# A change to a kernel

A Trainium2 kernel in raw Bass. Each change is traced through the code before it is run; then its result is given, and at the end why.

## The inputs

From the reference program:

~~~python
kernel_name = 'mk_decoder_preln_d2_seqx_r4_7cac3d'
~~~

The reference program's inputs, by name, type and shape:

~~~text
x: float32 [2, 1024, 256]
ctx_1024: float32 [2, 77, 256]
fside_BxSxS2_0: float32 [2, 1024, 77]
L0_attn_in_proj_w: float32 [1024, 256]
L0_attn_conv_w: float32 [512, 1, 4]
L0_attn_conv_b: float32 [512]
L0_attn_x_proj_w: float32 [48, 512]
L0_attn_dt_proj_w: float32 [512, 16]
L0_attn_dt_proj_b: float32 [512]
L0_attn_A_log: float32 [512, 16]
L0_attn_D: float32 [512]
L0_attn_out_proj_w: float32 [256, 512]
L0_xattn_Wq: float32 [256, 256]
L0_xattn_bq: float32 [256]
L0_xattn_Wk: float32 [256, 256]
L0_xattn_bk: float32 [256]
L0_xattn_Wv: float32 [256, 256]
L0_xattn_bv: float32 [256]
L0_xattn_Wo: float32 [256, 256]
L0_xattn_bo: float32 [256]
L0_xattn_distance_scaling: float32 []
L0_ffn_wg: float32 [256, 8]
L0_ffn_w1: float32 [8, 256, 1024]
L0_ffn_w2: float32 [8, 1024, 256]
L1_attn_ln1_g: float32 [256]
L1_attn_ln1_b: float32 [256]
L1_attn_ln2_g: float32 [256]
L1_attn_ln2_b: float32 [256]
L1_attn_ln3_g: float32 [256]
L1_attn_ln3_b: float32 [256]
L1_attn_w_pot: float32 [256, 2]
L1_attn_b_pot: float32 [2]
L1_attn_w_bk: float32 [2, 256]
L1_attn_b_bk: float32 [256]
L1_attn_w_qkv: float32 [256, 1536]
L1_attn_b_qkv: float32 [1536]
L1_attn_w_out: float32 [512, 256]
L1_attn_b_out: float32 [256]
L1_attn_w_ff1: float32 [256, 1024]
L1_attn_b_ff1: float32 [1024]
L1_attn_w_ff2: float32 [1024, 256]
L1_attn_b_ff2: float32 [256]
L1_xattn_Wq: float32 [256, 256]
L1_xattn_bq: float32 [256]
L1_xattn_Wk: float32 [256, 256]
L1_xattn_bk: float32 [256]
L1_xattn_Wv: float32 [256, 256]
L1_xattn_bv: float32 [256]
L1_xattn_Wo: float32 [256, 256]
L1_xattn_bo: float32 [256]
L1_ffn_gate_w: float32 [8, 256]
L1_ffn_w1: float32 [8, 1024, 256]
L1_ffn_w2: float32 [8, 256, 1024]
L1_ffn_w3: float32 [8, 1024, 256]
~~~

## The kernel

This version passes the check below. Parts that the changes do not touch are left out, as marked.

~~~python
from contextlib import ExitStack
import concourse.bass as bass
from concourse import mybir
from concourse.bass import ds
ALU = mybir.AluOpType
ACT = mybir.ActivationFunctionType
F32 = mybir.dt.float32
BF16 = mybir.dt.bfloat16
F32R = mybir.dt.float32r
U32 = mybir.dt.uint32
AX_X = mybir.AxisListType.X
P = 128
B, S, D = 2, 1024, 256
T = B * S
NT = T // P
TB = S // P
KD = D // P
# ... lines 18 to 20 left out
        self.eng, self.sem, self.n, self.base, self.k = eng, sem, 0, None, 0
# ... lines 22 to 36 left out
        self.base, self.k, self.per = i * per + self.n, 0, per
    def leave(self, trips):
        assert self.k == self.per, (self.k, self.per)
        self.base, self.n = None, self.n + trips * self.per
class LayerNorm:
    def __init__(self, g, ctx, name, src, dst, dstT, banks, gain=None, bias=None, split=None, stats=None, arrived=None):
        nc = g.nc
        self.g, self.src, self.dst, self.dstT, self.banks = g, src, dst, dstT, banks
        self.gain, self.bias, self.split = gain, bias, split
        sem = g.semaphores(name + "_")
        self.chain, self.var_ready, self.std_ready = sem("chain"), sem("var_ready"), sem("std_ready")
        self.xn_ready, self.tp_ready, self.xt_ready = sem("xn_ready"), sem("tp_ready"), sem("xt_ready")
        self.hi_ready, self.lo_ready = sem("hi_ready"), sem("lo_ready")
        if split:
            self.hi, self.lo = split
        sb = lambda n, s: ctx.enter_context(nc.sbuf_tensor(f"{name}_{n}", s, F32))
# ... lines 53 to 59 left out
        ch = Chain(dve, self.chain)
# ... lines 61 to 80 left out
    def dve_low(self, dve, t):
        dve.wait_ge(self.hi_ready, t + 1)
        n = slice(t * P, (t + 1) * P)
        dve.tensor_tensor(self.lo[:, :, n], self.bank_view(t), self.hi[:, :, n].bitcast(F32), ALU.subtract).then_inc(self.lo_ready, 1)
    def bank_view(self, t):
        return self.banks[t % len(self.banks)][:, 0:D].rearrange("p (k n) -> p k n", k=KD)
    def act(self, act):
        self.act_std(act)
        self.act_transposed(act)
    def act_std(self, act):
        act.wait_ge(self.var_ready, 1)
        act.activation(self.std[:, :], self.mv[:, :, 1], ACT.Sqrt, bias=self.g.eps[:, 0:1]).then_inc(self.std_ready, 1)
    def act_transposed(self, act):
# ... lines 94 to 121 stand in the diff
    return pe.matmul(out, al, bh, start=False, stop=last)
class G:
    def __init__(self, nc):
        self.nc, self.made = nc, []
# ... lines 126 to 139 left out
def same_place(nc, name, shape, dtype):
    with nc.sbuf_tensor(name, shape, dtype) as t:
        return t
def setup(g, ctx, a):
    nc = g.nc
    sb = lambda n, s, dt=F32: ctx.enter_context(nc.sbuf_tensor(n, s, dt))
    g.X = sb("X", [P, NT, D])
    g.XTr = same_place(nc, "XTr", [P, KD, T], F32R)
    g.XT = sb("XT", [P, KD, T])
    g.ident = sb("ident", [P, P])
    g.upper = sb("upper", [P, P])
    g.ones = sb("ones", [P, P])
# ... lines 152 to 154 left out
    g.PS = [g.ps[:, i, :] for i in range(8)]
    const_chain = g.semaphores("s_")("const_chain")
    g.x_loaded = [nc.alloc_semaphore(name=f"x_loaded{j}") for j in range(NT // 4)]
    with nc.Block() as block:
# ... lines 159 to 163 left out
        def _(pool):
# ... lines 165 to 170 left out
            ch.add(pool.affine_select(out=g.ident[:, :], in_=g.ident[:, :], compare_op=ALU.not_equal, fill=1.0,
                                      base=0, pattern=[[-1, P]], channel_multiplier=1))
            ch(pool.affine_select(out=g.upper[:, :], in_=g.ones[:, :], compare_op=ALU.is_ge, fill=0.0,
                                  base=0, pattern=[[1, P]], channel_multiplier=-1))
DI, NS, DC, R = 512, 16, 4, 16
# ... lines 176 to 179 left out
TC = W // P
NU = NS * CI
UR, HR, YR, AR, CR = 2, 8, 8, 6, 2
LAG = 5
# ... lines 184 to 187 left out
def mamba(g, a):
    nc = g.nc
    PS = g.PS
    with ExitStack() as ctx:
        sb = lambda n, s, dt=F32: ctx.enter_context(nc.sbuf_tensor(n, s, dt))
        sem = g.semaphores("m_")
# ... lines 194 to 202 left out
        XN = sb("m_XN", [P, TC, D])
# ... lines 204 to 211 left out
        BT = sb("BT", [P, 2, TC, NS])
        ZT = sb("ZT", [P, TC, DI])
        GD = sb("GD", [P, TC, CI, P])
        CB = sb("CB", [P, CR, 4, W])
# ... lines 216 to 224 left out
        rstd_ready, xn_ready = sem("rstd_ready"), sem("xn_ready")
        ones_ready, diag_ready, na_ready = sem("ones_ready"), sem("diag_ready"), sem("na_ready")
        xt_full, xt_ready = sem("xt_full"), sem("xt_ready")
# ... lines 228 to 230 left out
        xp_full, xp_ready, bt_full, bt_ready = sem("xp_full"), sem("xp_ready"), sem("bt_full"), sem("bt_ready")
# ... lines 232 to 724 left out
NH, HD, SK = 16, 16, 77
HALF = NH // 2
HW = HALF * SK
NCH = -(-HW // P)
# ... lines 729 to 733 left out
def attention(g, a, pre, sparse):
    nc = g.nc
    ps, PS = g.ps, g.PS
    with ExitStack() as ctx:
        sb = lambda n, s, dt=F32: ctx.enter_context(nc.sbuf_tensor(pre + n, s, dt))
        sem = g.semaphores(pre)
# ... lines 740 to 752 left out
        zeros = sb("zeros", [P, NCH * P])
        if sparse:
            SC = sb("SC", [P, NT, NH, SK])
# ... lines 756 to 766 left out
        else:
            LB = sb("LB", [P, NT, SK])
            scaling = sb("scaling", [P, 2])
            SC = sb("SC", [P, 2, NH, SK])
# ... lines 771 to 773 left out
        VD = nc.dram_tensor(pre + "values", (B, 2, NCH * P * P), F32).ap()
        loaded, hm, vz = sem("loaded"), sem("hm"), sem("vz")
        ln = LayerNorm(g, ctx, pre + "ln", g.X, XN, g.XT, PS[0:4], stats=g.x_stats)
# ... lines 777 to 796 left out
        with nc.Block() as block:
# ... lines 798 to 1025 left out
            def _(dve):
# ... lines 1027 to 1038 left out
                if sparse:
# ... lines 1040 to 1045 left out
                    def thresholds(half):
                        n = NT * NH // 2
                        R = slice(half * n, (half + 1) * n)
# ... lines 1049 to 1097 left out
                def add_out(i):
                    row = g.X[:, ds(i, 1), :].rearrange("p a (c n) -> p (a c) n", n=P)
# ... lines 1100 to 1162 left out
E = 8
F = 1024
FC = F // P
CAP = T // E
CB = CAP // P
NTE = NT * E
BIG = float(1 << 20)
class Router:
    def __init__(self, g, ctx, pre):
        nc = g.nc
        self.g = g
        sb = lambda n, s, dt=F32: ctx.enter_context(nc.sbuf_tensor(pre + "r_" + n, s, dt))
        sem = g.semaphores(pre + "r_")
        self.sb = sb
        self.wg = sb("wg", [P, KD, E])
        self.L, self.EX, self.A1, self.A2 = (sb(n, [P, NT, E]) for n in ("L", "EX", "A1", "A2"))
        self.TOT, self.CUM, self.first = (sb(n, [P, E, NT]) for n in ("TOT", "CUM", "first"))
        self.OH = sb("OH", [P, NT, E])
        self.PL = sb("PL", [P, NT, E])
        self.e8 = sb("e8", [P, E])
        self.logits_ready, self.exp_in, self.exp_out = sem("logits_ready"), sem("exp_in"), sem("exp_out")
        self.oh_ready, self.count_ready, self.const = sem("oh_ready"), sem("count_ready"), sem("const")
    def pool(self, pool):
        pool.iota(self.e8[:, :], pattern=[[1, E]], base=-E, channel_multiplier=0,
                  allow_small_or_imprecise_dtypes=True).then_inc(self.const, 1)
        pool.memset(self.first[:, :, :], 1.0).then_inc(self.const, 1)
        pool.wait_ge(self.const, 2)
# ... lines 1190 to 1200 stand in the diff
        pe.matmul(self.g.PS[5][:, 0:NTE], self.g.upper[:, :], oh, start=True, stop=True)
        pe.matmul(self.g.PS[6][:, 0:NTE], self.g.ones[:, :], oh, start=True, stop=True).then_inc(self.count_ready, 1)
    def wide(self, x):
        return x.unsqueeze(2).to_broadcast([P, NT, E])
    def row(self, x):
        return x.unsqueeze(1).to_broadcast([P, NT, E])
    def dve_first(self, dve, ch, best, onehot, low):
        ch(dve.tensor_tensor(self.A1[:, :, :], best, self.row(self.e8[:, :]), ALU.mult))
        ch(dve.tensor_reduce(low, self.A1[:, :, :], AX_X, ALU.min))
        ch(dve.tensor_tensor(onehot, self.row(self.e8[:, :]), self.wide(low), ALU.is_equal))
    def dve_places(self, dve, ch):
        dve.sem_inc(self.oh_ready, 1)
        dve.wait_ge(self.count_ready, 1)
        dve.wait_ge(self.const, 3)
        flat = lambda x: x[:, :, :].rearrange("p e t -> p (e t)")
        ch(dve.tensor_copy(self.TOT[:, :, :], self.g.PS[6][:, 0:NTE].rearrange("p (t e) -> p e t", e=E)))
        ch(dve.tensor_tensor_scan(flat(self.CUM), flat(self.first), flat(self.TOT), 0.0, ALU.mult, ALU.add))
        ch(dve.tensor_tensor(self.TOT[:, :, :], self.CUM[:, :, :], self.TOT[:, :, :], ALU.subtract))
        ch(dve.tensor_tensor(self.PL[:, :, :], self.g.PS[5][:, 0:NTE].rearrange("p (t e) -> p t e", e=E),
                             self.TOT[:, :, :].rearrange("p e t -> p t e"), ALU.add))
        ch(dve.tensor_scalar(self.PL[:, :, :], self.PL[:, :, :], 1.0, None, ALU.subtract))
def ffn0(g, a):
    nc, PS = g.nc, g.PS
    with ExitStack() as ctx:
        sb = lambda n, s, dt=F32: ctx.enter_context(nc.sbuf_tensor("f0_" + n, s, dt))
        sem = g.semaphores("f0_")
        WR = 2
        w1, w2 = sb("w1", [P, WR, KD, F]), sb("w2", [P, WR, FC, D])
        XN = sb("XN", [P, NT, D])
        rt = Router(g, ctx, "f0_")
        gate, low, loc, slot, keep, gk, t1 = (sb(n, [P, NT]) for n in ("gate", "low", "loc", "slot", "keep", "gk", "t1"))
        put, get = sb("put", [P, NT], U32), sb("get", [P, NT], U32)
        zeros = sb("zeros", [P, 2 * D])
        DI = sb("DI", [P, 2, CB, D])
        DIT = sb("DIT", [P, 2, 2, KD, CAP], F32R)
# ... lines 1236 to 1238 left out
        EO = sb("EO", [P, 2, CB, D])
        rows_in = nc.dram_tensor("f0_rows_in", (E * CAP, D), F32).ap()
        rows_out = nc.dram_tensor("f0_rows_out", (E * CAP, D), F32).ap()
        ln = LayerNorm(g, ctx, "f0_ln", g.X, XN, g.XT, PS[0:4], stats=g.x_stats)
        chain, wg_loaded = sem("chain"), sem("wg_loaded")
        w_loaded = [sem(f"w_loaded{i}") for i in range(WR)]
        zeroed, cleared = sem("zeroed"), sem("cleared")
        slots_ready, scattered = sem("slots_ready"), sem("scattered")
        di_loaded = [sem(f"di_loaded{i}") for i in range(2)]
        dtp_ready, dit_ready = sem("dtp_ready"), sem("dit_ready")
        h_ready, ht_ready, eo_ready, eo_copied = sem("h_ready"), sem("ht_ready"), sem("eo_ready"), sem("eo_copied")
        stored = [sem(f"stored{i}") for i in range(2)]
        gathered = [sem(f"gathered{i}") for i in range(NT // 4)]
        wh_ready, wl_ready, ditl_ready, hth_ready = sem("wh_ready"), sem("wl_ready"), sem("ditl_ready"), sem("hth_ready")
        added = sem("added")
        with nc.Block() as block:
# ... lines 1255 to 1372 left out
            def _(dve):
# ... lines 1374 to 1377 left out
                lg = PS[4][:, 0:NTE].rearrange("p (t e) -> p t e", e=E)
# ... lines 1379 to 1396 left out
                for e in range(E):
                    for s in range(CB):
                        dve.wait_ge(dit_ready, CB * e + s + 1)
                        rows = slice(s * P, (s + 1) * P)
                        dve.tensor_tensor(DIT[:, 1, e % 2, :, rows], PS[s][:, 0:D].rearrange("p (k n) -> p k n", k=KD),
                                          DIT[:, 0, e % 2, :, rows].bitcast(F32), ALU.subtract).then_inc(ditl_ready, 1)
# ... lines 1403 to 1406 left out
                for t in range(NT):
                    if t % 4 == 0:
                        dve.wait_ge(gathered[t // 4], 16 * 4)
                    dve.scalar_tensor_tensor(g.X[:, t, :], XN[:, t, :], gk[:, t:t + 1], g.X[:, t, :], ALU.mult, ALU.add).then_inc(added, 1)
                    g.keep_stats(dve, g.stats, g.X, added, t)
# ... lines 1412 to 1417 stand in the diff
    with ExitStack() as ctx:
        sb = lambda n, s, dt=F32: ctx.enter_context(nc.sbuf_tensor("f1_" + n, s, dt))
        sem = g.semaphores("f1_")
        WSZ = 2 * KD * F + FC * D
        PART = WSZ // 3
        W = sb("W", [P, 4 * WSZ], F32R)
# ... lines 1424 to 1453 stand in the diff
        stored = [sem(f"stored{i}") for i in range(2)]
        gathered = [sem(f"gathered{i}") for i in range(NT // 4)]
        hi_ready, lo_ready, ditl_ready, htl_ready = sem("hi_ready"), sem("lo_ready"), sem("ditl_ready"), sem("htl_ready")
        added, room_free, out_stored = sem("added"), sem("room_free"), sem("out_stored")
        WPARTS = ("f1_w1", "f1_w3", "f1_w2")
        def high_part(p):
            at = (p // 3 % 2) * 2 * WSZ + p % 3 * PART
            return W[:, at:at + PART]
        def low_part(p):
            at = (p // 3 % 2) * 2 * WSZ + WSZ + p % 3 * PART
            return W[:, at:at + PART]
        with nc.Block() as block:
            @block.sync
            def _(sp):
                sp.dma_start(rt.wg[:, :, :], a["f1_wg"]).then_inc(wg_loaded, 16)
# ... lines 1469 to 1493 stand in the diff
                sp.wait_ge(out_stored, 16 * (NT // 4))
            @block.gpsimd
            def _(pool):
# ... lines 1497 to 1502 stand in the diff
                        pool.dma_start(stage[:, p % 3, :], a[WPARTS[p % 3]][p // 3]).then_inc(w_loaded[p % 3], 16)
                def split(e):
                    for q in range(3):
                        p = 3 * e + q
                        hi, lo = high_part(p), low_part(p)
                        if e == 2:
                            pool.wait_ge(w_first[q], 16 * 3)
                        else:
                            pool.wait_ge(w_loaded[q], 16 * (e - 2))
                        pool.tensor_tensor(hi, stage[:, q, :], zeros[:, 0:1].to_broadcast([P, PART]), ALU.add).then_inc(hi_ready, 1)
                        pool.wait_ge(hi_ready, p + 1)
                        pool.tensor_tensor(lo, stage[:, q, :], hi.bitcast(F32), ALU.subtract).then_inc(lo_ready, 1)
# ... lines 1515 to 1527 stand in the diff
                    pool.wait_ge(eo_ready, last + 1)
# ... lines 1529 to 1554 stand in the diff
                    room = pe.value_load(tabi[0:1, 1, k:k + 1], min_val=0, max_val=2 * WSZ)
                    pe.wait_ge(lo_ready, ex * 3 + 2)
                    pe.wait_ge(ditl_ready, k + 1)
                    for w, ready, used in ((0, h1_ready, sg_ready), (1, h3_ready, hh_ready)):
                        if k >= 1:
                            pe.wait_ge(used, k)
                        for hf in range(2):
                            for kd in range(KD):
                                at = room + (w * KD * F + kd * F + hf * 512)
                                ins = products(pe, PS[2 * w + hf][:, :], DIT[:, 0, k % 2, kd, :], DIT[:, 1, k % 2, kd, :],
# ... lines 1565 to 1587 left out
                pe.sem_inc(eo_ready, 1)
                take_rows(0)
                for k in range(MB + 1):
                    if k >= 1:
                        turn(k - 1)
                    if k + 1 < MB:
                        take_rows(k + 1)
                    if k < MB:
                        now = up(k)
                    if k >= 1:
                        down(k - 1, *before)
# ... lines 1599 to 1618 stand in the diff
                            act.wait_ge(htp_ready, 2 * (k - 1) + hf + 1)
                            act.activation(HT[:, 0, (k - 1) % 2, 4 * hf:4 * hf + 4, :], PS[7 if hf else 4][:, :].rearrange("p (c n) -> p c n", c=4),
                                           ACT.Copy).then_inc(ht_ready, 1)
                    if k + 1 < MB:
                        rows(k + 1)
                    if k < MB:
                        act.wait_ge(h1_ready, k + 1)
# ... lines 1626 to 1654 stand in the diff
                    if banned is not None:
                        ch(dve.tensor_tensor(v3(rt.A1), v3(MK), banned, ALU.mult))
                        ch(dve.tensor_tensor(v3(MK), v3(MK), v3(rt.A1), ALU.subtract))
                    dve.wait_ge(rt.exp_out, q + 1)
# ... lines 1659 to 1707 stand in the diff
                            dve.wait_ge(ht_ready, 2 * (k - 1) + hf + 1)
                            dve.tensor_tensor(HT[:, 1, (k - 1) % 2, 4 * hf:4 * hf + 4, :], PS[7 if hf else 4][:, :].rearrange("p (c n) -> p c n", c=4),
                                              HT[:, 0, (k - 1) % 2, 4 * hf:4 * hf + 4, :].bitcast(F32), ALU.subtract).then_inc(htl_ready, 1)
                    if k + 1 < MB:
                        rows_lo(k + 1)
                    if k < MB:
                        dve.wait_ge(sg_ready, k + 1)
# ... lines 1715 to 1722 stand in the diff
                                dve.wait_ge(added, 8 * j + t % 4 + 1)
                            dve.scalar_tensor_tensor(g.X[:, t, :], GR[:, t, q, :], m[:, t:t + 1], g.X[:, t, :], ALU.mult,
                                                     ALU.add).then_inc(added, 1)
CL = 32
NC = S // CL
PAIRS, HDW = 4, 64
ETA, DT_STEP, FLOOR = 0.1, 0.01, 0.1
GS = 8
NG = CL // GS
def mixer1(g, a):
    nc = g.nc
    with ExitStack() as ctx:
        Hrow = ctx.enter_context(nc.sbuf_tensor("Hrow", [P, NT, D], F32))
        x = Scratch(nc)
        XN = ctx.enter_context(nc.sbuf_tensor("h_XN", [P, NT, D], F32))
        w = MixerWeights(g, ctx)
        POT = same_place(nc, "r_POT", [2, T], F32)
        lo = ctx.enter_context(nc.sbuf_tensor("mix_lo", [P, KD, T], F32R))
# ... lines 1741 to 1747 left out
        sb = lambda n, s, dt=F32: ctx.enter_context(g.nc.sbuf_tensor("mix_" + n, s, dt))
# ... lines 1749 to 1769 left out
    for dst, name in names:
# ... lines 1771 to 1780 left out
            self.sp = sb("sp", [P, 5, CL + NT])
# ... lines 1782 to 1795 left out
def mixer_core(g, a, Hrow, XN, x, POT, w, halves):
    nc, PS, ps = g.nc, g.PS, g.ps
    NP = PAIRS
    NQ = 2 * PAIRS * P
    with ExitStack() as ctx:
        sb = lambda n, s, dt=F32: ctx.enter_context(nc.sbuf_tensor("h_" + n, s, dt))
        sem = g.semaphores("h_")
# ... lines 1803 to 1807 left out
        GR = sb("GR", [3, T])
# ... lines 1809 to 1825 left out
        hi, lo = halves
        CH, Dn, DD, nDi, sp, CT, tm, mx, rc = x.CH, x.Dn, x.DD, x.nDi, x.sp, x.CT, x.tm, x.mx, x.rc
# ... lines 1828 to 1833 left out
        xn_ready, tp_ready, xt_ready = sem("xn_ready"), sem("tp_ready"), sem("xt_ready")
        bp_ready, bp_added, pot_scaled, pot_ready, pot_copied = (
            sem(n) for n in ("bp_ready", "bp_added", "pot_scaled", "pot_ready", "pot_copied"))
# ... lines 1837 to 1854 left out
        xr_ready, xr_turned, hi_ready, lo_ready = sem("xr_ready"), sem("xr_turned"), sem("hi_ready"), sem("lo_ready")
# ... lines 1856 to 1904 left out
                def low_first(k):
                    pool.wait_ge(uh_ready, KD)
                    for c in range(2):
                        n = slice(c * 512, (c + 1) * 512)
                        pool.tensor_tensor(w.l1[:, k, n], w.w1[:, k, n], w.h1[:, k, n].bitcast(F32), ALU.subtract).then_inc(ul_ready, 1)
# ... lines 1910 to 2483 left out
    nc, PS = g.nc, g.PS
    with ExitStack() as ctx:
        sb = lambda n, s, dt=F32: ctx.enter_context(nc.sbuf_tensor("g_" + n, s, dt))
        sem = g.semaphores("g_")
        bf1, bf2, h1, l1, h2, l2 = w.bf1, w.bf2, w.h1, w.l1, w.h2, w.l2
        hi, lo = halves
# ... lines 2490 to 2561 left out
def build(nc, a, out, which=range(6)):
    g = G(nc)
    g.out = out
    with ExitStack() as ctx:
        setup(g, ctx, a)
        g.end_stage()
        for stage in [STAGES[w] for w in which]:
# ... lines 2569 to 2572 left out
        with nc.semaphore("stored") as stored, nc.Block() as block:
# ... lines 2574 to 2639 left out
    rows = r.results[0]["out_rows"]
    return np.ascontiguousarray(rows.transpose(1, 0, 2)).reshape(B, S, D)
~~~

## The check

Each version is built for the chip and then run in the instruction-level simulator with its race detector on. The run must end, and the outputs must be finite and agree with the reference within bounds. A version can fail by a data race, a semaphore race, a deadlock, NaN or inf, wrong values, a read of memory that it has not written, or a refusal by the build. The simulator fills memory that was never written with NaN and refuses most reads of bytes that still belong to an earlier tile.

## Change 1, to the kernel above

~~~diff
--- before.py
+++ after.py
@@ -94,28 +94,32 @@
         if self.dstT is None and not self.split:
             return
         for t in range(NT):
-            act.wait_ge(self.tp_ready, t + 1)
-            bank = self.banks[t % len(self.banks)]
-            if self.split:
-                act.activation(self.hi[:, :, t * P:(t + 1) * P], self.bank_view(t), ACT.Copy).then_inc(self.hi_ready, 1)
-                continue
-            if self.gain is None:
-                act.activation(self.dstT[:, :, t * P:(t + 1) * P],
-                               bank[:, 0:D].rearrange("p (k n) -> p k n", k=KD), ACT.Copy).then_inc(self.xt_ready, 1)
-            else:
-                for k in range(KD):
-                    ins = act.activation(self.dstT[:, k, t * P:(t + 1) * P], bank[:, k * P:(k + 1) * P], ACT.Identity,
-                                         bias=self.bias[:, k:k + 1], scale=self.gain[:, k:k + 1])
-                ins.then_inc(self.xt_ready, 1)
+            self.act_tile(act, t)
+    def act_tile(self, act, t):
+        act.wait_ge(self.tp_ready, t + 1)
+        bank = self.banks[t % len(self.banks)]
+        if self.split:
+            act.activation(self.hi[:, :, t * P:(t + 1) * P], self.bank_view(t), ACT.Copy).then_inc(self.hi_ready, 1)
+            return
+        if self.gain is None:
+            act.activation(self.dstT[:, :, t * P:(t + 1) * P],
+                           bank[:, 0:D].rearrange("p (k n) -> p k n", k=KD), ACT.Copy).then_inc(self.xt_ready, 1)
+        else:
+            for k in range(KD):
+                ins = act.activation(self.dstT[:, k, t * P:(t + 1) * P], bank[:, k * P:(k + 1) * P], ACT.Identity,
+                                     bias=self.bias[:, k:k + 1], scale=self.gain[:, k:k + 1])
+            ins.then_inc(self.xt_ready, 1)
     def pe(self, pe):
         for t in range(NT):
-            pe.wait_ge(self.xn_ready, t + 1)
-            if t >= len(self.banks):
-                pe.wait_ge(self.lo_ready if self.split else self.xt_ready, t + 1 - len(self.banks))
-            bank = self.banks[t % len(self.banks)]
-            for k in range(KD):
-                ins = pe.transpose(bank[:, k * P:(k + 1) * P], self.dst[:, t, k * P:(k + 1) * P], self.g.ident[:, :])
-            ins.then_inc(self.tp_ready, 1)
+            self.pe_tile(pe, t)
+    def pe_tile(self, pe, t):
+        pe.wait_ge(self.xn_ready, t + 1)
+        if t >= len(self.banks):
+            pe.wait_ge(self.lo_ready if self.split else self.xt_ready, t + 1 - len(self.banks))
+        bank = self.banks[t % len(self.banks)]
+        for k in range(KD):
+            ins = pe.transpose(bank[:, k * P:(k + 1) * P], self.dst[:, t, k * P:(k + 1) * P], self.g.ident[:, :])
+        ins.then_inc(self.tp_ready, 1)
 def products(pe, out, ah, al, bh, bl, first, last):
     pe.matmul(out, ah, bh, start=first, stop=False)
     pe.matmul(out, ah, bl, start=False, stop=False)
@@ -1190,11 +1194,14 @@
         pool.memset(self.first[:, :, 0:1], 0.0).then_inc(self.const, 1)
     def pe_logits(self, pe, ln):
         for t in range(NT):
-            pe.wait_ge(ln.xt_ready, t + 1)
-            for kd in range(KD):
-                ins = pe.matmul(self.g.PS[4][:, t * E:(t + 1) * E], self.g.XT[:, kd, t * P:(t + 1) * P], self.wg[:, kd, :],
-                                start=(kd == 0), stop=(kd == KD - 1))
-        ins.then_inc(self.logits_ready, 1)
+            self.pe_logits_tile(pe, ln, t)
+    def pe_logits_tile(self, pe, ln, t):
+        pe.wait_ge(ln.xt_ready, t + 1)
+        for kd in range(KD):
+            ins = pe.matmul(self.g.PS[4][:, t * E:(t + 1) * E], self.g.XT[:, kd, t * P:(t + 1) * P], self.wg[:, kd, :],
+                            start=(kd == 0), stop=(kd == KD - 1))
+        if t == NT - 1:
+            ins.then_inc(self.logits_ready, 1)
     def pe_counts(self, pe):
         pe.wait_ge(self.oh_ready, 1)
         oh = self.OH[:, :, :].rearrange("p t e -> p (t e)")
@@ -1412,6 +1419,7 @@
                 g.keep_stats(dve, g.stats, g.X, added, NT)
     g.x_stats = g.stats
 MB = 2 * T // P + E - 1
+KEPT = 16
 def ffn1(g, a):
     nc, PS = g.nc, g.PS
     I32 = mybir.dt.int32
@@ -1424,30 +1432,45 @@
         stage = sb("stage", [P, 3, PART])
         XN = sb("XN", [P, NT, D])
         rt = Router(g, ctx, "f1_")
-        OH1, OH2, AB, MK = (sb(n, [P, NT, E]) for n in ("OH1", "OH2", "AB", "MK"))
+        OH1, OH2, AB, MK, LG = (sb(n, [P, NT, E]) for n in ("OH1", "OH2", "AB", "MK", "LG"))
         m1, m2, low, mult1, mult2, t1 = (sb(n, [P, NT]) for n in ("m1", "m2", "low", "mult1", "mult2", "t1"))
-        idx = [sb(f"idx{i}", [P, NT], U32) for i in range(2)]
+        SL, BK, LW = (sb(n, [P, 2, NT]) for n in ("SL", "BK", "LW"))
+        SLI = sb("SLI", [P, 2, NT], I32)
+        lane, tile_no, pair_no = sb("lane", [P, P]), sb("tile_no", [P, NT]), sb("pair_no", [P, 2])
+        slot_id = sb("slot_id", [P, MB])
+        slot_row = sb("slot_row", [P, MB], I32)
+        slot_out = sb("slot_out", [P, MB], U32)
         nb, start, ends = (sb(n, [P, E]) for n in ("nb", "start", "ends"))
         nbi = sb("nbi", [P, E], I32)
         blk = sb("blk", [P, MB])
         cmp = sb("cmp", [P, MB, E])
         tab = sb("tab", [P, 3, MB + 1])
         tabi = sb("tabi", [P, 3, MB + 1], I32)
-        zeros = sb("zeros", [P, 3 * D])
-        DI = sb("DI", [P, 3, D])
+        zeros = sb("zeros", [P, 2])
+        DI = sb("DI", [P, 4, D])
+        kept = g.XT[:, :, :].rearrange("p k n -> p (k n)").rearrange("p (b d) -> p b d", d=D)
         DIT = sb("DIT", [P, 2, 2, KD, P], F32R)
+        onehots = same_place(nc, "f1_onehots", [P, 2, NT, P + 3 * MB], BF16)
+        AH, EQ, BH = onehots[:, :, :, 0:P], onehots[:, :, :, P:P + MB], onehots[:, :, :, P + MB:P + 3 * MB]
         HT = sb("HT", [P, 2, 2, FC, P], F32R)
         SG, HH = (XN[:, 8 * q:8 * q + 8, :].rearrange("p t d -> p (t d)").rearrange("p (u f) -> p u f", f=F) for q in range(2))
         EO = sb("EO", [P, 2, D])
         GR = W[:, 0:2 * NT * D].bitcast(F32).rearrange("p (t q d) -> p t q d", q=2, d=D)
         rows_in = nc.dram_tensor("f1_rows_in", (MB * P, D), F32).ap()
         rows_out = nc.dram_tensor("f1_rows_out", (MB * P, D), F32).ap()
+        xn_rows = nc.dram_tensor("f1_xn_rows", (T + 1, D), F32).ap()
+        y_rows = nc.dram_tensor("f1_y_rows", (2 * T + 1, D), F32).ap()
         ln = LayerNorm(g, ctx, "f1_ln", g.X, XN, g.XT, PS[0:4], stats=g.x_stats)
         chain, wg_loaded = sem("chain"), sem("wg_loaded")
         w_first, w_loaded = ([sem(f"{n}{i}") for i in range(3)] for n in ("w_first", "w_loaded"))
-        zeroed, cleared, consts = sem("zeroed"), sem("cleared"), sem("consts")
-        slots_ready, scattered = sem("slots_ready"), sem("scattered")
-        di_loaded = [sem(f"di_loaded{i}") for i in range(3)]
+        zeroed, xn_stored, consts = sem("zeroed"), sem("xn_stored"), sem("consts")
+        slots_ready, eq_ready, ah_ready = sem("slots_ready"), sem("eq_ready"), sem("ah_ready")
+        bt_ready, bp_ready = sem("bt_ready"), sem("bp_ready")
+        ids_summed, ids_ready, scattered = sem("ids_summed"), sem("ids_ready"), sem("scattered")
+        first_in = [sem(f"first_in{i}") for i in range(KEPT)]
+        spill_in, spill_out, fetched = ([sem(f"{n}{i}") for i in range(4)] for n in ("spill_in", "spill_out", "fetched"))
+        slot_free = [sem(f"slot_free{i}") for i in range(MB - 2 - 2 * KEPT)]
+        di_loaded = [sem(f"di_loaded{i}") for i in range(4)]
         dtp_ready, dit_ready = sem("dtp_ready"), sem("dit_ready")
         h1_ready, h3_ready, sg_ready, hh_ready = sem("h1_ready"), sem("h3_ready"), sem("sg_ready"), sem("hh_ready")
         htp_ready, ht_ready, eo_ready, eo_copied = sem("htp_ready"), sem("ht_ready"), sem("eo_ready"), sem("eo_copied")
@@ -1469,25 +1492,38 @@
                 for q in range(3):
                     sp.dma_start(stage[:, q, :], a[WPARTS[q]][0]).then_inc(w_first[q], 16)
                 sp.wait_ge(zeroed, 1)
-                for q in range(MB // 3):
-                    sp.dma_start(rows_in[q * 3 * P:(q + 1) * 3 * P, :].rearrange("(p r) d -> p (r d)", r=3),
-                                 zeros[:, :]).then_inc(cleared, 16)
+                sp.dma_start(xn_rows[0:1, :].rearrange("a (p c) -> (a p) c", c=2), zeros[:, :]).then_inc(xn_stored, 16)
+                for j in range(NT // 4):
+                    sp.wait_ge(ln.xn_ready, 4 * (j + 1))
+                    sp.dma_start(xn_rows[1 + 4 * j * P:1 + 4 * (j + 1) * P, :].rearrange("(t p) d -> p t d", p=P),
+                                 XN[:, 4 * j:4 * j + 4, :]).then_inc(xn_stored, 16)
                 for p in range(3, 9):
                     sp.wait_ge(lo_ready, p - 2)
                     sp.dma_start(stage[:, p % 3, :], a[WPARTS[p % 3]][p // 3]).then_inc(w_first[p % 3], 16)
-                sp.wait_ge(scattered, 16 * 2 * NT)
+                for n in range(MB - KEPT):
+                    k = KEPT + n
+                    sp.wait_ge(spill_in[n % 4], 16 * (n // 4 + 1))
+                    sp.dma_start(rows_in[k * P:(k + 1) * P, :], DI[:, n % 4, :]).then_inc(spill_out[n % 4], 16)
                 LAG = 4
-                for k in range(MB + LAG):
+                for n in range(MB - KEPT + LAG):
+                    k = KEPT + n
                     if k < MB:
-                        if k >= 3:
-                            sp.wait_ge(dtp_ready, k - 2)
-                        sp.dma_start(DI[:, k % 3, :], rows_in[k * P:(k + 1) * P, :]).then_inc(di_loaded[k % 3], 16)
-                    if k >= LAG:
-                        o = k - LAG
+                        if n >= 4:
+                            sp.wait_ge(dtp_ready, k - 3)
+                        else:
+                            sp.wait_ge(spill_out[n], 16 * ((MB - KEPT + 3 - n) // 4))
+                        sp.dma_start(DI[:, n % 4, :], rows_in[k * P:(k + 1) * P, :]).then_inc(di_loaded[n % 4], 16)
+                    o = k - LAG
+                    if KEPT <= o < MB - 2:
                         sp.wait_ge(eo_copied, o + 1)
                         sp.dma_start(rows_out[o * P:(o + 1) * P, :], EO[:, o % 2, :]).then_inc(stored[o % 2], 16)
-                for n in range(2):
-                    sp.wait_ge(stored[n], 16 * ((MB + 1 - n) // 2))
+                for free in slot_free:
+                    sp.wait_ge(free, 16)
+                sp.wait_ge(scattered, 16 * (MB - len(slot_free)))
+                for j in range(NT // 4):
+                    sp.dma_start(GR[:, 4 * j:4 * j + 4, :, :],
+                                 y_rows[1 + 8 * j * P:1 + 8 * (j + 1) * P, :].rearrange("(t p q) d -> p t q d", p=P, q=2)).then_inc(
+                        gathered[j], 16)
                 for j in range(NT // 4):
                     sp.wait_ge(added, 8 * (j + 1))
                     sp.dma_start(g.out[:, 4 * j:4 * j + 4, :], g.X[:, 4 * j:4 * j + 4, :]).then_inc(out_stored, 16)
@@ -1497,6 +1533,12 @@
                 pool.memset(zeros[:, :], 0.0).then_inc(zeroed, 1)
                 rt.pool(pool)
                 pool.iota(blk[:, :], pattern=[[1, MB]], base=0, channel_multiplier=0,
+                          allow_small_or_imprecise_dtypes=True).then_inc(consts, 1)
+                pool.iota(lane[:, :], pattern=[[1, P]], base=0, channel_multiplier=0,
+                          allow_small_or_imprecise_dtypes=True).then_inc(consts, 1)
+                pool.iota(tile_no[:, :], pattern=[[1, NT]], base=0, channel_multiplier=0,
+                          allow_small_or_imprecise_dtypes=True).then_inc(consts, 1)
+                pool.iota(pair_no[:, :], pattern=[[1, 2]], base=1, channel_multiplier=2,
                           allow_small_or_imprecise_dtypes=True).then_inc(consts, 1)
                 def load(p):
                     if p < 3 * E:
@@ -1515,13 +1557,16 @@
                         pool.wait_ge(lo_ready, p + 1)
                         load(p + 3)
                 pool.wait_ge(zeroed, 1)
+                pool.wait_ge(xn_stored, 16 * (1 + NT // 4))
+                pool.wait_ge(ids_ready, 1)
+                for k in range(MB):
+                    n = k - KEPT
+                    if n >= 4:
+                        pool.wait_ge(spill_out[n % 4], 16 * (n // 4))
+                    pool.indirect_dma_start(out=kept[:, k, :] if n < 0 else DI[:, n % 4, :], out_offset=None, in_=xn_rows,
+                                            in_offset=bass.IndirectOffsetOnAxis(ap=slot_row[:, k:k + 1].bitcast(U32), axis=0),
+                                            bounds_check=T, oob_is_err=False).then_inc(first_in[k] if n < 0 else spill_in[n % 4], 16)
                 pool.wait_ge(slots_ready, 1)
-                pool.wait_ge(cleared, 16 * (MB // 3))
-                for t in range(NT):
-                    for q in range(2):
-                        pool.indirect_dma_start(out=rows_in, out_offset=bass.IndirectOffsetOnAxis(ap=idx[q][:, t:t + 1], axis=0),
-                                                in_=XN[:, t, :], in_offset=None, bounds_check=MB * P - 1,
-                                                oob_is_err=False).then_inc(scattered, 16)
                 pool.wait_ge(lo_ready, 6)
                 for e in range(2, E):
                     last = pool.value_load(tabi[0:1, 2, e - 2:e - 1], min_val=0, max_val=MB)
@@ -1529,26 +1574,60 @@
                     pool.sem_inc(room_free, 1)
                     pool.wait_ge(room_free, e - 1)
                     split(e)
-                pool.wait_ge(eo_ready, MB + 1)
-                for n in range(2):
-                    pool.wait_ge(stored[n], 16 * ((MB + 1 - n) // 2))
-                for t in range(NT):
-                    for q in range(2):
-                        pool.indirect_dma_start(out=GR[:, t, q, :], out_offset=None, in_=rows_out,
-                                                in_offset=bass.IndirectOffsetOnAxis(ap=idx[q][:, t:t + 1], axis=0),
-                                                bounds_check=MB * P - 1, oob_is_err=False).then_inc(gathered[t // 4], 16)
+                def scatter(k, rows, done):
+                    pool.indirect_dma_start(out=y_rows, out_offset=bass.IndirectOffsetOnAxis(ap=slot_out[:, k:k + 1], axis=0),
+                                            in_=rows, in_offset=None, bounds_check=2 * T, oob_is_err=False).then_inc(done, 16)
+                def fetch_back(n):
+                    if n == 0:
+                        pool.wait_ge(scattered, 16 * KEPT)
+                    if n >= KEPT:
+                        pool.wait_ge(slot_free[n - KEPT], 16)
+                    pool.wait_ge(stored[n % 2], 16 * (n // 2 + 1))
+                    pool.dma_start(kept[:, n % KEPT, :], rows_out[(KEPT + n) * P:(KEPT + n + 1) * P, :]).then_inc(fetched[n % 4], 16)
+                for k in range(KEPT):
+                    pool.wait_ge(eo_copied, k + 1)
+                    scatter(k, kept[:, k, :], scattered)
+                last = MB - 2 - KEPT
+                for i in range(last + 2):
+                    if i < last:
+                        fetch_back(i)
+                    n = i - 2
+                    if n >= 0:
+                        pool.wait_ge(fetched[n % 4], 16 * (n // 4 + 1))
+                        scatter(KEPT + n, kept[:, n % KEPT, :], slot_free[n] if n < len(slot_free) else scattered)
+                for k in range(MB - 2, MB):
+                    pool.wait_ge(eo_copied, k + 1)
+                    scatter(k, EO[:, k % 2, :], scattered)
             @block.tensor
             def _(pe):
-                ln.pe(pe)
-                pe.wait_ge(wg_loaded, 16)
-                rt.pe_logits(pe, ln)
+                for t in range(NT + 2):
+                    if t < NT:
+                        ln.pe_tile(pe, t)
+                    if t == 2:
+                        pe.wait_ge(wg_loaded, 16)
+                    if t >= 2:
+                        rt.pe_logits_tile(pe, ln, t - 2)
                 rt.pe_counts(pe)
+                for q in range(2):
+                    pe.wait_ge(bt_ready, q + 1)
+                    pe.wait_ge(bp_ready, q + 1)
+                    for t in range(NT):
+                        if t % 8 == 0:
+                            pe.wait_ge(ah_ready, 2 * q + t // 8 + 1)
+                        ins = pe.matmul(PS[7][:, 0:2 * MB], AH[:, q, t, :], BH[:, q, t, :], start=(q == 0 and t == 0),
+                                        stop=(q == 1 and t == NT - 1))
+                ins.then_inc(ids_summed, 1)
                 def take_rows(k):
-                    pe.wait_ge(di_loaded[k % 3], 16 * (k // 3 + 1))
+                    n = k - KEPT
+                    if n < 0:
+                        pe.wait_ge(first_in[k], 16)
+                    else:
+                        pe.wait_ge(di_loaded[n % 4], 16 * (n // 4 + 1))
+                    rows = kept[:, k, :] if n < 0 else DI[:, n % 4, :]
                     if k >= 1:
                         pe.wait_ge(ditl_ready, k)
                     for kd in range(KD):
-                        ins = pe.transpose(PS[6][:, kd * P:(kd + 1) * P], DI[:, k % 3, kd * P:(kd + 1) * P], g.ident[:, :])
+                        ins = pe.transpose(PS[6][:, kd * P:(kd + 1) * P], rows[:, kd * P:(kd + 1) * P], g.ident[:, :])
                     ins.then_inc(dtp_ready, 1)
                 def up(k):
                     ex = pe.value_load(tabi[0:1, 0, k:k + 1], min_val=0, max_val=E - 1)
@@ -1599,20 +1678,24 @@
                     before = now
             @block.scalar
             def _(act):
-                def split_high(e):
-                    for q in range(3):
-                        act.wait_ge(w_first[q], 16 * (e + 1))
-                        act.activation(high_part(3 * e + q), stage[:, q, :], ACT.Copy).then_inc(hi_ready, 1)
-                ln.act(act)
-                split_high(0)
+                def split_high(e, q):
+                    act.wait_ge(w_first[q], 16 * (e + 1))
+                    act.activation(high_part(3 * e + q), stage[:, q, :], ACT.Copy).then_inc(hi_ready, 1)
+                ln.act_std(act)
+                for t in range(NT):
+                    ln.act_tile(act, t)
+                    if t in (7, 11, 15):
+                        split_high(0, (7, 11, 15).index(t))
+                act.wait_ge(consts, 4)
                 for q in range(2):
-                    act.wait_ge(rt.exp_in, q + 1)
-                    act.activation(rt.EX[:, :, :], rt.L[:, :, :], ACT.Exp).then_inc(rt.exp_out, 1)
-                split_high(1)
+                    act.wait_ge(eq_ready, q + 1)
+                    act.activation(BH[:, q, :, MB:2 * MB], EQ[:, q, :, :], ACT.Copy, scale=pair_no[:, q:q + 1]).then_inc(bp_ready, 1)
                 def rows(k):
                     act.wait_ge(dtp_ready, k + 1)
                     act.activation(DIT[:, 0, k % 2, :, :], PS[6][:, 0:D].rearrange("p (k n) -> p k n", k=KD), ACT.Copy).then_inc(dit_ready, 1)
                 rows(0)
+                for q in range(3):
+                    split_high(1, q)
                 for k in range(MB + 1):
                     if k >= 1:
                         for hf in range(2):
@@ -1626,29 +1709,94 @@
                         act.activation(SG[:, k % 2, :].rearrange("p (h f) -> p h f", h=2), g.ps[:, 0:2, :], ACT.Silu).then_inc(sg_ready, 1)
                     if k >= 1:
                         act.wait_ge(eo_ready, k + 1)
-                        if k >= 3:
-                            act.wait_ge(stored[(k - 1) % 2], 16 * ((k - 1) // 2))
-                        act.activation(EO[:, (k - 1) % 2, :], PS[5][:, 0:D], ACT.Copy).then_inc(eo_copied, 1)
+                        n = k - 1 - KEPT
+                        if n >= 2:
+                            act.wait_ge(stored[n % 2], 16 * (n // 2))
+                        act.activation(kept[:, k - 1, :] if n < 0 else EO[:, n % 2, :], PS[5][:, 0:D], ACT.Copy).then_inc(eo_copied, 1)
+                    if k in (2, 3):
+                        act.wait_ge(rt.exp_in, k - 1)
+                        act.activation(rt.EX[:, :, :], rt.L[:, :, :], ACT.Exp).then_inc(rt.exp_out, 1)
             @block.vector
             def _(dve):
                 ch = Chain(dve, chain)
                 ln.dve(dve)
+                def low_first(p):
+                    dve.wait_ge(hi_ready, p + 1)
+                    dve.tensor_tensor(low_part(p), stage[:, p % 3, :], high_part(p).bitcast(F32), ALU.subtract).then_inc(lo_ready, 1)
+                low_first(0)
+                low_first(1)
                 dve.wait_ge(rt.const, 3)
                 dve.wait_ge(rt.logits_ready, 1)
                 v3 = lambda x: x[:, :, :]
                 lg = PS[4][:, 0:NTE].rearrange("p (t e) -> p t e", e=E)
-                ch(dve.tensor_copy(v3(rt.PL), lg))
-                ch(dve.tensor_scalar(v3(AB), v3(rt.PL), -1.0, None, ALU.mult))
-                ch(dve.tensor_tensor(v3(AB), v3(AB), v3(rt.PL), ALU.max))
-                ch(dve.tensor_reduce(m1[:, :], v3(rt.PL), AX_X, ALU.max))
+                ch(dve.tensor_copy(v3(LG), lg))
+                ch(dve.tensor_reduce(m1[:, :], v3(LG), AX_X, ALU.max))
+                ch(dve.tensor_tensor(v3(rt.A2), v3(LG), rt.wide(m1[:, :]), ALU.is_equal))
+                rt.dve_first(dve, ch, v3(rt.A2), v3(OH1), low[:, :])
+                ch(dve.scalar_tensor_tensor(v3(rt.A2), v3(OH1), -3.0e38, v3(LG), ALU.mult, ALU.add))
+                ch(dve.tensor_reduce(m2[:, :], v3(rt.A2), AX_X, ALU.max))
+                ch(dve.tensor_tensor(v3(rt.A2), v3(rt.A2), rt.wide(m2[:, :]), ALU.is_equal))
+                rt.dve_first(dve, ch, v3(rt.A2), v3(OH2), low[:, :])
+                ch(dve.tensor_tensor(v3(rt.OH), v3(OH1), v3(OH2), ALU.add))
+                rt.dve_places(dve, ch)
+                ch(dve.tensor_scalar(nbi[:, :], rt.CUM[:, :, NT - 1], float(P - 1), None, ALU.add))
+                ch(dve.tensor_scalar(nbi[:, :], nbi[:, :], 7, None, ALU.arith_shift_right))
+                ch(dve.tensor_copy(nb[:, :], nbi[:, :]))
+                ch(dve.tensor_tensor_scan(ends[:, :], g.ones[:, 0:E], nb[:, :], 0.0, ALU.mult, ALU.add))
+                ch(dve.tensor_tensor(start[:, :], ends[:, :], nb[:, :], ALU.subtract))
+                ch(dve.scalar_tensor_tensor(v3(rt.PL), rt.row(start[:, :]), float(P), v3(rt.PL), ALU.mult, ALU.add))
+                for q, oh in enumerate((OH1, OH2)):
+                    ch(dve.tensor_tensor(v3(rt.A1), v3(rt.PL), v3(oh), ALU.mult))
+                    ch(dve.tensor_reduce(SL[:, q, :], v3(rt.A1), AX_X, ALU.add))
+                ch(dve.tensor_copy(v3(SLI), v3(SL)))
+                ch(dve.tensor_scalar(v3(SLI), v3(SLI), 7, None, ALU.arith_shift_right))
+                ch(dve.tensor_copy(v3(BK), v3(SLI)))
+                ch(dve.scalar_tensor_tensor(v3(LW), v3(BK), -float(P), v3(SL), ALU.mult, ALU.add))
+                dve.wait_ge(consts, 4)
+                for q in range(2):
+                    dve.tensor_tensor(EQ[:, q, :, :], blk[:, :].unsqueeze(1).to_broadcast([P, NT, MB]),
+                                      BK[:, q, :].unsqueeze(2).to_broadcast([P, NT, MB]), ALU.is_equal).then_inc(eq_ready, 1)
+                    dve.wait_ge(eq_ready, q + 1)
+                    dve.tensor_tensor(BH[:, q, :, 0:MB], EQ[:, q, :, :],
+                                      tile_no[:, :].unsqueeze(2).to_broadcast([P, NT, MB]), ALU.mult).then_inc(bt_ready, 1)
+                    for hf in range(2):
+                        ts = slice(8 * hf, 8 * hf + 8)
+                        dve.tensor_tensor(AH[:, q, ts, :], lane[:, :].unsqueeze(1).to_broadcast([P, 8, P]),
+                                          LW[:, q, ts].unsqueeze(2).to_broadcast([P, 8, P]), ALU.is_equal).then_inc(ah_ready, 1)
+                ch(dve.tensor_tensor(cmp[:, :, :], blk[:, :].unsqueeze(2).to_broadcast([P, MB, E]),
+                                     ends[:, :].unsqueeze(1).to_broadcast([P, MB, E]), ALU.is_ge))
+                ch(dve.memset(tab[:, :, :], 0.0))
+                ch(dve.tensor_reduce(tab[:, 0, 0:MB], cmp[:, :, :], AX_X, ALU.add))
+                dve.wait_ge(ids_summed, 1)
+                ch(dve.tensor_copy(slot_id[:, :], PS[7][:, MB:2 * MB]))
+                ch(dve.scalar_tensor_tensor(slot_id[:, :], PS[7][:, 0:MB], float(2 * P), slot_id[:, :], ALU.mult, ALU.add))
+                ch(dve.tensor_scalar(slot_row[:, :], slot_id[:, :], 1.0, None, ALU.add))
+                ch(dve.tensor_scalar(slot_row[:, :], slot_row[:, :], 1, None, ALU.arith_shift_right))
+                dve.tensor_copy(slot_out[:, :], slot_id[:, :]).then_inc(ids_ready, 1)
+                ch(dve.tensor_scalar(tab[:, 0, 0:MB], tab[:, 0, 0:MB], float(E - 1), None, ALU.min))
+                ch(dve.tensor_copy(tabi[:, 0, :], tab[:, 0, :]))
+                ch(dve.tensor_scalar(tabi[:, 1, :], tabi[:, 0, :], 1, None, ALU.bitwise_and))
+                ch(dve.tensor_copy(tab[:, 1, :], tabi[:, 1, :]))
+                ch(dve.tensor_scalar(tab[:, 1, :], tab[:, 1, :], float(2 * WSZ), None, ALU.mult))
+                ch(dve.tensor_copy(tab[:, 2, 0:E], ends[:, :]))
+                ch(dve.tensor_copy(tabi[:, 1:3, :], tab[:, 1:3, :]))
+                dve.sem_inc(slots_ready, 1)
+                low_first(2)
+                def rows_lo(k):
+                    dve.wait_ge(dit_ready, k + 1)
+                    dve.tensor_tensor(DIT[:, 1, k % 2, :, :], PS[6][:, 0:D].rearrange("p (k n) -> p k n", k=KD),
+                                      DIT[:, 0, k % 2, :, :].bitcast(F32), ALU.subtract).then_inc(ditl_ready, 1)
+                rows_lo(0)
+                for p in range(3, 6):
+                    low_first(p)
                 def weight(m, banned, out, q):
                     ch(dve.tensor_tensor(v3(rt.A2), v3(AB), rt.wide(m), ALU.max))
                     if q:
-                        ch(dve.tensor_tensor(v3(rt.L), v3(rt.PL), rt.wide(m), ALU.subtract))
+                        ch(dve.tensor_tensor(v3(rt.L), v3(LG), rt.wide(m), ALU.subtract))
                         ch(dve.tensor_scalar(v3(rt.L), v3(rt.L), 0.0, None, ALU.min))
                         dve.sem_inc(rt.exp_in, 1)
                     else:
-                        dve.tensor_tensor(v3(rt.L), v3(rt.PL), rt.wide(m), ALU.subtract).then_inc(rt.exp_in, 1)
+                        dve.tensor_tensor(v3(rt.L), v3(LG), rt.wide(m), ALU.subtract).then_inc(rt.exp_in, 1)
                         dve.wait_ge(rt.exp_in, 1)
                     ch(dve.scalar_tensor_tensor(v3(rt.A1), v3(rt.A2), 0.02, v3(rt.L), ALU.mult, ALU.add))
                     ch(dve.tensor_scalar(v3(MK), v3(rt.A1), 0.0, None, ALU.is_ge))
@@ -1659,49 +1807,6 @@
                     ch(dve.tensor_tensor(v3(rt.A1), v3(rt.EX), v3(MK), ALU.mult))
                     ch(dve.tensor_reduce(t1[:, :], v3(rt.A1), AX_X, ALU.add))
                     ch(dve.reciprocal(out, t1[:, :]))
-                weight(m1[:, :], None, mult1[:, :], 0)
-                ch(dve.tensor_tensor(v3(rt.A2), v3(rt.PL), rt.wide(m1[:, :]), ALU.is_equal))
-                rt.dve_first(dve, ch, v3(rt.A2), v3(OH1), low[:, :])
-                ch(dve.tensor_scalar(v3(rt.A2), v3(OH1), -3.0e38, None, ALU.mult))
-                ch(dve.tensor_tensor(v3(rt.A2), v3(rt.PL), v3(rt.A2), ALU.add))
-                ch(dve.tensor_reduce(m2[:, :], v3(rt.A2), AX_X, ALU.max))
-                ch(dve.tensor_tensor(v3(rt.A2), v3(rt.A2), rt.wide(m2[:, :]), ALU.is_equal))
-                rt.dve_first(dve, ch, v3(rt.A2), v3(OH2), low[:, :])
-                weight(m2[:, :], v3(OH1), mult2[:, :], 1)
-                ch(dve.tensor_tensor(v3(rt.OH), v3(OH1), v3(OH2), ALU.add))
-                rt.dve_places(dve, ch)
-                ch(dve.tensor_scalar(nbi[:, :], rt.CUM[:, :, NT - 1], float(P - 1), None, ALU.add))
-                ch(dve.tensor_scalar(nbi[:, :], nbi[:, :], 7, None, ALU.arith_shift_right))
-                ch(dve.tensor_copy(nb[:, :], nbi[:, :]))
-                ch(dve.tensor_tensor_scan(ends[:, :], g.ones[:, 0:E], nb[:, :], 0.0, ALU.mult, ALU.add))
-                ch(dve.tensor_tensor(start[:, :], ends[:, :], nb[:, :], ALU.subtract))
-                ch(dve.tensor_scalar(start[:, :], start[:, :], float(P), None, ALU.mult))
-                ch(dve.tensor_tensor(v3(rt.PL), v3(rt.PL), rt.row(start[:, :]), ALU.add))
-                for q, oh in enumerate((OH1, OH2)):
-                    ch(dve.tensor_tensor(v3(rt.A1), v3(rt.PL), v3(oh), ALU.mult))
-                    ch(dve.tensor_reduce(t1[:, :], v3(rt.A1), AX_X, ALU.add))
-                    ch(dve.tensor_copy(idx[q][:, :], t1[:, :]))
-                dve.wait_ge(consts, 1)
-                ch(dve.tensor_tensor(cmp[:, :, :], blk[:, :].unsqueeze(2).to_broadcast([P, MB, E]),
-                                     ends[:, :].unsqueeze(1).to_broadcast([P, MB, E]), ALU.is_ge))
-                ch(dve.memset(tab[:, :, :], 0.0))
-                ch(dve.tensor_reduce(tab[:, 0, 0:MB], cmp[:, :, :], AX_X, ALU.add))
-                ch(dve.tensor_scalar(tab[:, 0, 0:MB], tab[:, 0, 0:MB], float(E - 1), None, ALU.min))
-                ch(dve.tensor_copy(tabi[:, 0, :], tab[:, 0, :]))
-                ch(dve.tensor_scalar(tabi[:, 1, :], tabi[:, 0, :], 1, None, ALU.bitwise_and))
-                ch(dve.tensor_copy(tab[:, 1, :], tabi[:, 1, :]))
-                ch(dve.tensor_scalar(tab[:, 1, :], tab[:, 1, :], float(2 * WSZ), None, ALU.mult))
-                ch(dve.tensor_copy(tab[:, 2, 0:E], ends[:, :]))
-                ch(dve.tensor_copy(tabi[:, 1:3, :], tab[:, 1:3, :]))
-                dve.sem_inc(slots_ready, 1)
-                for p in range(6):
-                    dve.wait_ge(hi_ready, p + 1)
-                    dve.tensor_tensor(low_part(p), stage[:, p % 3, :], high_part(p).bitcast(F32), ALU.subtract).then_inc(lo_ready, 1)
-                def rows_lo(k):
-                    dve.wait_ge(dit_ready, k + 1)
-                    dve.tensor_tensor(DIT[:, 1, k % 2, :, :], PS[6][:, 0:D].rearrange("p (k n) -> p k n", k=KD),
-                                      DIT[:, 0, k % 2, :, :].bitcast(F32), ALU.subtract).then_inc(ditl_ready, 1)
-                rows_lo(0)
                 for k in range(MB + 1):
                     if k >= 1:
                         for hf in range(2):
@@ -1715,8 +1820,14 @@
                         dve.wait_ge(h3_ready, k + 1)
                         dve.tensor_tensor(HH[:, k % 2, :].rearrange("p (h f) -> p h f", h=2), SG[:, k % 2, :].rearrange("p (h f) -> p h f", h=2),
                                           g.ps[:, 2:4, :], ALU.mult).then_inc(hh_ready, 1)
+                    if k == 1:
+                        ch(dve.tensor_scalar(v3(AB), v3(LG), -1.0, None, ALU.mult))
+                        ch(dve.tensor_tensor(v3(AB), v3(AB), v3(LG), ALU.max))
+                        weight(m1[:, :], None, mult1[:, :], 0)
+                    if k == 2:
+                        weight(m2[:, :], v3(OH1), mult2[:, :], 1)
                 for j in range(NT // 4):
-                    dve.wait_ge(gathered[j], 16 * 8)
+                    dve.wait_ge(gathered[j], 16)
                     for q, m in enumerate((mult1, mult2)):
                         for t in range(4 * j, 4 * j + 4):
                             if q:
~~~

### Trace

1. Hunks in order.
 - `LayerNorm.act_transposed` and `pe` are cut into `act_tile(t)` and `pe_tile(t)`.
 - `pe_logits` is cut into `pe_logits_tile`, still on PS[4].
 - `KEPT = 16` is new. So are LG, SL, BK, LW, SLI, lane, tile_no, pair_no, slot_id, slot_row, slot_out, `kept` (a view of g.XT), `onehots` (bf16, placed where HT goes), `xn_rows` and `y_rows`, and new semaphores.
 - SP stores XN to `xn_rows`, spills and reloads DI in four slots, stores EO, and loads GR from `y_rows`.
 - Pool gets three more iotas, gathers by `slot_row`, `scatter`, and `fetch_back`.
 - PE interleaves LN and logits, sums ids into PS[7], and takes rows from `kept` or DI.
 - ACT spreads `split_high`, adds a scaled copy into BH, writes EO into `kept`, and moves Exp into the block loop at `k in (2, 3)`.
 - DVE reorders the routing and moves `weight` into the block loop at `k == 1` and `k == 2`.

2. Sizes. MB = 2·2048/128 + 7 = 39. `kept` splits 2·2048 columns into 16 blocks of 256. `onehots` takes 2·16·(128+117)·2 = 15680 bytes and HT takes 2·2·8·128·4 = 16384, so the overlay stays inside HT. HT is first written after `htp_ready`, which PE raises after its id matmuls. The overlay closes.

3. Slot ids. `pair_no` is 1 + 2p + q and `tile_no` is scaled by 2P = 256, so an id is 2·token + q + 1, at most 4096 = 2T. `slot_row` is (id+1)>>1, which gives token+1, or 0 for an empty slot. The largest bf16 value is 256, which is exact. Row 0 of `xn_rows` is zeroed from `zeros` [P, 2]. The values are right.

4. Does the gather into `kept` overwrite XT while PE reads it? Pool waits `ids_ready`, which DVE raises after `ids_summed`, which PE raises after all logits. PE reads `kept[:, k, :]` behind `first_in[k]`. Closed.

5. Spill ring, 23 blocks. Gather n=4 waits `spill_out[0]` ≥ 16, and spill n waits `spill_in[n % 4]`. Reloads n=0..3 wait for (26−n)//4 = 6, 6, 6, 5 spills, which matches the blocks per slot. Reload k with n ≥ 4 waits `dtp_ready` k−3, meaning block k−4 was transposed. Closed.

6. Output ring. SP stores o = 16..36: 11 even and 10 odd. ACT at n=22 waits `stored[0]` ≥ 176, which is the 11 even stores. `fetch_back` runs n = 0..20, and n ≥ 16 waits `slot_free[0..4]`. `scattered` receives 16 + 16 + 2 = 34 and SP waits for MB − 5 = 34. The counts agree.

7. Several scatters write row 0 of `y_rows` for empty slots with no wait between them. Could that be a data race? Nothing orders those writes among the first 16 scatters, and the 896 empty slots lie in the tails of several expert blocks and the spare blocks. The row is never read, since GR loads from row 1. How the detector treats indirect rows is not printed, so this stays possible. It arises only after `eo_copied` values, meaning after blocks have run.

8. Start-up order. DVE does `low_first(0)` and `low_first(1)` after LN; ACT raises `hi_ready` at t = 7 and 11, so they proceed. `rows_lo(0)` needs `dit_ready` 1, then `dtp_ready` 1, then `first_in[0]`, which pool issues without a spill wait. SP waits up to `lo_ready` 6 before spilling. DVE reaches `low_first(5)` after `rows_lo(0)`, and ACT runs `split_high(1, q)` after `rows(0)`. No cycle so far.

9. Does the move of Exp fit the move of `weight`? DVE at the end of its trip k=1 runs `weight(m1[:, :], None, mult1[:, :], 0)`. That raises `exp_in` to 1, computes A1 and MK, and then stops at `dve.wait_ge(rt.exp_out, q + 1)`, that is 1. DVE issues in order, so nothing of its trip k=2 runs until ACT performs the first Exp.

10. ACT's Exp for it is `if k in (2, 3): act.wait_ge(rt.exp_in, k - 1)`. For `exp_in` 1 this is at k=2, placed after `act.wait_ge(eo_ready, k + 1)`, so after `eo_ready` ≥ 3.

11. What gives `eo_ready` 3? PE gives one by `pe.sem_inc(eo_ready, 1)` before its loop. The old pool code waited for `MB + 1` in total, so each of the 39 `down` calls gives one. Value 3 therefore means `down(0)` and `down(1)` are done. `down(1)` is PE's last act of its trip k=2.

12. What does `down(1)` need? Its body is in lines left out. Block 1's low half HT[:, 1, 1] is written by DVE with `.then_inc(htl_ready, 1)` at DVE trip k=2, since the slot is `(k - 1) % 2` and it waits `ht_ready` 2(k−1)+hf+1 = 3 and 4. The printed `products` shape takes a high and a low part of both operands, and `htl_ready` exists so that the HT consumer, PE, waits on it. Block 1's second product cannot be formed before that DVE write.

13. Can PE reach `down(1)` otherwise? `turn(1)` needs HH of block 1, which DVE writes at k=1 before `weight`. `take_rows(3)` needs `ditl_ready` 3, given by `rows_lo(2)` at DVE k=1. `up(2)` needs `ditl_ready` 3, `sg_ready` 2 and `hh_ready` 2, all given. So PE gets to `down(1)` and stops on the low half.

14. The loop closes. DVE waits `exp_out` 1 at the end of k=1. ACT would raise it only after `eo_ready` 3. PE raises that only after `down(1)`. `down(1)` needs `htl_ready` from DVE k=2. Could ACT have passed an Exp earlier? At k=1 the test `k in (2, 3)` is false, and the old Exp loop before `rows(0)` is removed. No other line raises `exp_out`.

15. Is the same true of a later pair? The second Exp sits at ACT k=3 after `eo_ready` 4, and DVE's second `weight` is at k=2, so the same one-trip lag holds there.

16. Ranking. The cycle over `exp_out`, `eo_ready` and `htl_ready` occurs on every schedule, at block 1. The row 0 scatters would come later: pool issues them only after its expert splits, the first of which waits for room through PE's `eo_ready` progress. The one reservation is that the wait inside `down` is not printed. The forecast is a hang.

Verdict before the run: it deadlocks (chance of passing: 7 in 100).

### Result

The version deadlocked.

~~~text
DeadlockException: Deadlock detected!
simulate(): machine quiescent with 20 timeline(s) still parked — deadlock:
  core 0 I-16663: parked on SemWait { wait: SyncWait { sync_type: semaphore, id: 174, ant_name: Some("f1_dtp_ready"), wait_mode: sem_ge_imm, wait_value: Some(17), wait_reg: None }, receive_overhead_ns: 0 }
  core 0 I-16925: parked on SemWait { wait: SyncWait { sync_type: semaphore, id: 182, ant_name: Some("f1_eo_ready"), wait_mode: sem_ge_reg, wait_value: None, wait_reg: Some("Pool_tmp_16922") }, receive_overhead_ns: 8 }
  core 0 I-18054: parked on SemWait { wait: SyncWait { sync_type: semaphore, id: 193, ant_name: Some("f1_htl_ready"), wait_mode: sem_ge_imm, wait_value: Some(4), wait_reg: None }, receive_overhead_ns: 12 }
  core 0 I-28572: parked on SemWait { wait: SyncWait { sync_type: semaphore, id: 182, ant_name: Some("f1_eo_ready"), wait_mode: sem_ge_imm, wait_value: Some(3), wait_reg: None }, receive_overhead_ns: 8 }
[cut]
~~~

## Trying a fix

Steps 9 to 14 found this. The message shows PE parked on `f1_htl_ready` 4, inside `down(1)`, and ACT on `f1_eo_ready` 3; DVE's wait for `exp_out` is presumably in the cut part. Each Exp must run one ACT trip earlier, in the trip of its `weight`.

~~~diff
--- before.py
+++ after.py
@@ -1714,6 +1714,6 @@
                             act.wait_ge(stored[n % 2], 16 * (n // 2))
                         act.activation(kept[:, k - 1, :] if n < 0 else EO[:, n % 2, :], PS[5][:, 0:D], ACT.Copy).then_inc(eo_copied, 1)
-                    if k in (2, 3):
-                        act.wait_ge(rt.exp_in, k - 1)
+                    if k in (1, 2):
+                        act.wait_ge(rt.exp_in, k)
                         act.activation(rt.EX[:, :, :], rt.L[:, :, :], ACT.Exp).then_inc(rt.exp_out, 1)
             @block.vector
~~~

At k=1 ACT needs only `eo_ready` 2, and DVE gives `htl_ready` 2 before its first `weight`; at k=2 it needs `eo_ready` 3, with `htl_ready` 4 already given before the second. ACT supplies `ht_ready`, `dit_ready` and `sg_ready` before either Exp, so no new cycle forms. The ring counts balance. The main risk is a fault the hang hid: unordered scatters of empty slots into row 0 of `y_rows`, which the detector may call a race. Chance of passing: 77 in 100.

The patched version failed with a data race.

~~~text
RaceCondition: Single-core race (core 0)
WRITE(f1_y_rows) without proper synchronization with prior op WRITE(f1_y_rows) that updates f1_scattered to 144, but this WRITE only waited on f1_scattered >= 0 since its last clear or decrement (225 increments before that are not counted). Both are SDMA packets (numbered per (queue, engine) ring, over the whole run, in the order their producers registered them): prior is packets on SWDGE queue 0 (qPoolDynamic) engines 0,1,2,3,4,5,6,7,8,9,10,11,12,13,14,15 (#94 on engine 0); current is packets on SWDGE queue 0 (qPoolDynamic) engines 1,2,3,4,5,6,7,8,9,10,11,12,13,14,15 (#97 on engine 0): the tw [cut]
[cut]
~~~

### A second try, on top of the first

The first fault is gone: pool now issues scatters, and the race it hid shows, the one step 7 held possible. Two writes to `f1_y_rows` lack an order. The prior one brings `f1_scattered` to 144 = 16·9, so it is `scatter(8, ...)`; the current one waited on none, and 225 increments precede that wait. An empty slot has `slot_id` 0, and the added `slot_out` copies it, so partly filled blocks write row 0 together. Real ids, 1 to 4096, are distinct, so row 0 is likely the shared one. The rest of the message is cut. A repair must keep empty slots from writing. A wait between scatters would still leave repeats inside one scatter. Adding BIG where `slot_id` is 0, after `slot_row` is computed, puts them past `bounds_check=2 * T`.

~~~diff
--- before.py
+++ after.py
@@ -1773,4 +1773,6 @@
                 ch(dve.tensor_scalar(slot_row[:, :], slot_id[:, :], 1.0, None, ALU.add))
                 ch(dve.tensor_scalar(slot_row[:, :], slot_row[:, :], 1, None, ALU.arith_shift_right))
+                ch(dve.tensor_scalar(tab[:, 1, 0:MB], slot_id[:, :], 0.0, None, ALU.is_equal))
+                ch(dve.scalar_tensor_tensor(slot_id[:, :], tab[:, 1, 0:MB], BIG, slot_id[:, :], ALU.mult, ALU.add))
                 dve.tensor_copy(slot_out[:, :], slot_id[:, :]).then_inc(ids_ready, 1)
                 ch(dve.tensor_scalar(tab[:, 0, 0:MB], tab[:, 0, 0:MB], float(E - 1), None, ALU.min))
~~~

Every written row now has one writer, and rows 1 to 4096 are still all written before `GR` loads them. BIG is 1048576, exact in fp32 and above 4096; `slot_row` keeps its 0. `tab[:, 1, :]` is free there and is rewritten later. No new tile is needed, and the semaphore counts stay, provided a scatter with skipped rows still adds 16. The remaining risk is a detector that compares scatters more coarsely than by row, or a later hidden fault. Chance of passing: 77 in 100.

The patched version passed the check.

The pass confirms both edits together. It does not show that row 0 alone raced, and the patched version was not run on a chip. The patch cures both faults and keeps the change. `ids_ready`, and with it the gathers, now waits for two more vector operations. It could be raised once `slot_row` is complete, if the scatters then had another wait that covers the write of `slot_out`. That PE stands "inside `down(1)`" rests on left-out lines. "225 increments precede that wait" misreads the message, which places them before the semaphore's last clear or decrement. "A repair must keep empty slots from writing" is too strict: a spare row of its own for each empty slot would also keep the writes apart.

## Why change 1 failed

Two rules decide the case. The first comes from the code: a wait must not depend on work queued behind it on the waiting engine. Before the change, both Exps stood ahead of the scalar engine's block loop and both `weight` calls ahead of the vector engine's, so neither handshake waited for a block. The Trainium skill gives VectorE and ScalarE strict FIFO queues, so a chip would hang too (not run).

The second is that DMA writes to one destination need an order or separate rows. Sharing the Pool queue does not order them. The Trainium skill says that only the full completion count shows that a DMA's data has landed, and that destination indices must be unique within one DMA. Before the change, each scatter used the real slots of `idx`, which are distinct, and empty slots issued no write. The new scatters go by block, so empty slots have indices too. Row 0 is never read, so no wrong value is shown to follow from this race.

The trace in hindsight. The forecast was right, by the real cause. Steps 9 to 14 decided it, closing at step 14. Steps 11 and 12 rested on the left-out body of `down`; the parked waits on `f1_htl_ready` 4 and `f1_eo_ready` 3 that the result prints bear both out. Step 16's remark that Pool first waits for room is borne out by the register wait on `f1_eo_ready`.

Step 7's doubt, several scatters writing row 0 of `y_rows`, was hidden by the hang. The first try let the run reach the scatters, and the checker then reported two unordered writes to that tensor. The message names no row. Real ids are distinct, and the patched version, which skips the empty slots, passed, so row 0 is the reading that fits. Step 16 ranked the two faults in the order in which they appeared.

To carry over. When work that hands a value between two engines is moved into a pipelined block loop, list for each wait which trip of which engine raises it, and check that the answering instruction does not need a later trip of the engine that waits. When a scatter goes by slot, check also where its empty slots write.
